# A change to a kernel

A Trainium2 kernel in raw Bass. Each change is traced through the code before it is run; then its result is given, and at the end why.

## The kernel

This version passes the check below. Parts that the changes do not touch are left out, as marked.

~~~python
import concourse.bass as bass
from concourse import mybir
from contextlib import ExitStack, contextmanager
F32 = mybir.dt.float32
F32R = mybir.dt.float32r
U8 = mybir.dt.uint8
ALU = mybir.AluOpType
ACT = mybir.ActivationFunctionType
AX = mybir.AxisListType
class Chain:
    def __init__(self, eng, sem):
        self.eng, self.sem, self.base, self.n = eng, sem, 1, 0
    def link(self, ins):
        self.n += 1
        ins.then_inc(self.sem, 1)
        self.eng.wait_ge(self.sem, self.base + self.n)
# ... lines 17 to 24 left out
class RoutingAhead:
    def __init__(self, nc, name, ctx, x_shape, router_t, bias, logits):
        B, M, D = x_shape
        P = 128
        KD, E = D // P, router_t.shape[1]
# ... lines 30 to 37 left out
    def load(self, eng):
        E = self.experts
# ... lines 40 to 42 left out
def perceiver_attention(nc, ctx_rows, ctx_cols, x_in, keep_mask, ln_cols, wq, wkv, wout,
                        ln_o_g, ln_o_b, gate, x_out, ahead):
    B, M, D = x_in.shape
    N = ctx_rows.shape[1]
    P = 128
    HD = 64
    INNER = wq.shape[1]
    PAIRS = INNER // P
    HALF = INNER // 2
    KD = D // P
    KEYS = N + M
    CT = (N + P - 1) // P
    FULL, REST = N // CT, N % CT
# ... lines 56 to 67 left out
    HB = B // 2
# ... lines 69 to 72 left out
    SCALE = HD ** -0.5
    QP = PAIRS // 2
    HM = HB * M
    with ExitStack() as ctx:
        def sb(name, shape, dt=F32, where=ctx):
            return where.enter_context(nc.sbuf_tensor("a_" + name, shape, dt))
        def ps(name, shape):
# ... lines 80 to 87 stand in the diff
        wv_hi = sb("wv_hi", [P, KD, INNER], F32R)
        wv_lo = sb("wv_lo", [P, KD, INNER], F32R)
        wout_sb = sb("wout_sb", [P, PAIRS, D])
        rows = sb("rows", [P, CT, D])
        kvin_hi = [sb("kvin_hi0", [P, KD, KEYS], F32R)]
        with ExitStack() as early:
            kvin_raw = [sb("kvin_raw0", [P, KD, KEYS], where=early)]
        kvin_lo = [sb("kvin_lo0", [P, KD, KEYS], F32R)]
        with ExitStack() as early:
            qs_hi = sb("qs_hi", [P, HB, PAIRS, M], F32R, where=early)
            qs_lo = sb("qs_lo", [P, HB, PAIRS, M], F32R, where=early)
        kvin_hi.append(sb("kvin_hi1", [P, KD, KEYS], F32R))
        with ExitStack() as early:
            kvin_raw.append(sb("kvin_raw1", [P, KD, KEYS], where=early))
# ... lines 102 to 115 stand in the diff
        mask_u8 = sb("mask_u8", [P, N], U8)
        mask_add = sb("mask_add", [P, KEYS])
        res = sb("res", [P, D])
        xn_t = sb("xn_t", [P, KD, M])
# ... lines 120 to 143 left out
        norm_dram = nc.dram_tensor("a_norm_dram", [B, N, 2], F32, kind="Internal").ap()
        spread_norm = rows[:, :, :].rearrange("p t d -> p (t d)")[:, 0:2 * N].rearrange("p (n s) -> p n s", s=2)
# ... lines 146 to 149 left out
        cols_loaded = sem("cols_loaded")
        o_gain_loaded = sem("o_gain_loaded")
        stage = [wout_sb[:, :, :].rearrange("p k n -> p (k n)")[:, INNER * n:INNER * n + INNER] for n in range(KD)]
        w_loaded = [sem(f"w_loaded{n}") for n in range(2 * KD)]
# ... lines 154 to 159 stand in the diff
        res_loaded = sem("res_loaded")
        res_done = sem("res_done")
        o_gain_done = sem("o_gain_done")
        x_stored = sem("x_stored")
        const_done = sem("const_done")
# ... lines 165 to 171 left out
        norm_loaded = sem("norm_loaded")
        ctx_loaded = sem("ctx_loaded")
        scaled_done = sem("scaled_done")
# ... lines 175 to 183 left out
        lt_hi_done = sem("lt_hi_done")
        lt_lo_done = sem("lt_lo_done")
        lt_stored = sem("lt_stored")
        lt_loaded = sem("lt_loaded")
# ... lines 188 to 194 stand in the diff
        vt_loaded = sem("vt_loaded")
        k_ready = sem("k_ready")
        k_hi_done = sem("k_hi_done")
        kv_free = [sem(f"kv_free{n}") for n in range(2)]
# ... lines 199 to 209 left out
        x_done = sem("x_done")
        xn_done = sem("xn_done")
        xt_ready = sem("xt_ready")
        routed = sem("routed")
# ... lines 214 to 219 stand in the diff
        GAINED = [[], [], [0], [1], [2, 3], [], [], []]
        SPLIT = [[], [], [], [0], [1], [2, 3], [], []]
        def extras(i, hp):
            own = OWN if i else FIRST_OWN
# ... lines 224 to 231 left out
        def turned(i, hp):
            return [j for j, at in ((i - 2, 1), (i - 1 if i == B - 1 else -1, 7)) if j >= 0 and hp == at]
        def led(i, hp):
            return [j for j, at in ((i - 2, 4),) if j >= 0 and hp == at]
# ... lines 236 to 249 left out
        for part in range(2):
            take(kv_use, ("k", 0, part))
        for i in range(B):
            for hp in range(PAIRS):
# ... lines 254 to 262 left out
                if n + 1 < PAIRS * B:
                    for part in range(2):
                        take(kv_use, ("k", n + 1, part))
# ... lines 266 to 285 left out
        def q_bank(u):
            ring = Q_RING[u]
            if ring in ("t", "o"):
                return t_ps if ring == "t" else o_ps
            n = int(ring[-1])
            return kv_ps[:, n, :] if ring[0] == "k" else l_bank(n)
# ... lines 292 to 300 left out
        def _(sp):
            def load_rows(b):
                sp.dma_start(rows[0:FULL, :, :], ctx_rows[b, 0:FULL * CT, :].rearrange("(t p) d -> p t d", p=FULL)).then_inc(rows_loaded, 16)
                sp.dma_start(rows[FULL:RP, 0:REST, :], ctx_rows[b, FULL * CT:N, :].rearrange("(p t) d -> p t d", t=REST)).then_inc(rows_loaded, 16)
            def load_context(b):
                sp.dma_start(kvin_raw[b % 2][:, :, 0:N], ctx_cols[b]).then_inc(ctx_loaded, 16)
            def store_norm(b):
                sp.wait_ge(norm_ready, b + 1)
                sp.dma_start(norm_dram[b, 0:FULL * CT, :].rearrange("(t p) s -> p t s", p=FULL), mean_var[0:FULL, 0:CT, :]).then_inc(norm_stored, 16)
                sp.dma_start(norm_dram[b, FULL * CT:N, :].rearrange("(p t) s -> p t s", t=REST), mean_var[FULL:RP, 0:REST, :]).then_inc(norm_stored, 16)
            def load_norm(b):
                sp.wait_ge(norm_stored, 32 * (b + 1))
                sp.dma_start(spread_norm, norm_dram[b:b + 1, 0:N, :].to_broadcast([P, N, 2])).then_inc(norm_loaded, 16)
            def load_mask(b):
                sp.dma_start(mask_u8[0:M, :], keep_mask[b, :].rearrange("(a n) -> a n", a=1).to_broadcast([M, N])).then_inc(mask_loaded, 16)
            def load_latents(b):
                if b == 0:
                    for dst, src in ((kvin_hi, lt_hi), (kvin_lo, lt_lo)):
                        sp.dma_start(dst[0][:, :, N:KEYS].bitcast(F32), src[:, :, 0:M].bitcast(F32)).then_inc(lt_loaded, 16)
                    return
                for dst, src in ((kvin_hi, lt_dram_hi), (kvin_lo, lt_dram_lo)):
                    for first, end, at in ((0, M, N),) if b % 2 == 0 else ((0, HD, KEYS - HD), (HD, M, N)):
                        sp.dma_start(dst[b % 2][:, :, at:at + end - first].bitcast(F32), src[:, :, M * b + first:M * b + end].rearrange("k p m -> p k m")).then_inc(lt_loaded, 16)
            def load_queries(b):
                sp.dma_start(q_hi[:, :, :].bitcast(F32), q_dram_hi[b]).then_inc(q_loaded, 16)
                sp.dma_start(q_lo[:, :, :].bitcast(F32), q_dram_lo[b]).then_inc(q_loaded, 16)
# ... lines 327 to 335 stand in the diff
            for h in range(2):
                for p in PARTS:
                    sp.dma_start(lat[p, HB * h:HB * h + HB, :], x_in[HB * h:HB * h + HB, p, :].rearrange("b p d -> p b d")).then_inc(l_loaded[h], 16)
            sp.dma_start(cols[:, :, :], ln_cols).then_inc(cols_loaded, 16)
            sp.dma_start(wq_sb[:, :, :], wq.rearrange("(k p) n -> p k n", p=P)).then_inc(wq_loaded, 16)
# ... lines 341 to 347 left out
            load_norm(0)
            for t, src in ((gain_o, ln_o_g), (bias_o, ln_o_b)):
                sp.dma_start(t[:, :], src.rearrange("(a n) -> a n", a=1).to_broadcast([P, D])).then_inc(o_gain_loaded, 16)
            sp.dma_start(tanh_g[:, :], gate.to_broadcast([P, 1])).then_inc(o_gain_loaded, 16)
# ... lines 352 to 372 stand in the diff
            wait_read(sp, *(("tail", u) for u in range(TAILS)))
            sp.dma_start(vt_dram.rearrange("u p d -> p u d"), wout_sb[:, :, :]).then_inc(vt_stored, 16)
            sp.wait_ge(vt_stored, 16)
            sp.dma_start(wout_sb[:, :, :], wout.rearrange("(k p) n -> p k n", p=P)).then_inc(wout_loaded, 16)
            sp.wait_ge(zero_v, 1)
            for b in range(B):
# ... lines 379 to 399 left out
                if b + 2 < B:
                    sp.wait_ge(scaled_done, KD * (b + 2))
# ... lines 402 to 412 left out
        def _(pool):
            pool.sem_inc(pool_chain, 1)
            own = Chain(pool, pool_chain)
            nc.gpsimd.memset(ident[:, :], 0.0).then_inc(const_done, 1)
            nc.gpsimd.memset(eps[:, :], EPS).then_inc(const_done, 1)
            pool.wait_ge(const_done, 1)
# ... lines 419 to 434 stand in the diff
            pool.wait_ge(o_gain_done, 2)
            def add_bias(b):
                pool.wait_ge(res_loaded, 16 * (b + 1))
                nc.gpsimd.tensor_tensor(res[0:M, :], res[0:M, :], bias_o[0:M, :], ALU.add).then_inc(res_done, 1)
            for b in range(B):
                if b + 1 < B:
                    scale(b + 1)
                add_bias(b)
        @block.scalar
        def _(act):
            act.wait_ge(const_done, 2)
            nc.scalar.activation(warm[:, :], eps[:, :], ACT.Sqrt, bias=eps[:, :])
            dev = [0]
            def deviations(first, end):
                dev[0] += 1
                act.wait_ge(var_done, dev[0])
                nc.scalar.activation(std[:, first:end], mean_var[:, first:end, 1], ACT.Sqrt, bias=eps[:, :]).then_inc(std_done, 1)
            def prepare(p, k):
                act.wait_ge(in_done, KD * p + k + 1)
                nc.scalar.activation(kvin_hi[p % 2][:, k, 0:N], kvin_raw[p % 2][:, k, 0:N], ACT.Copy).then_inc(in_hi_done, 1)
# ... lines 455 to 462 stand in the diff
                half, t = divmod(v, END)
                n = KROWS[t]
                act.wait_ge(v_ready, TAILS + VS * i + v + 1)
                if v == 0 and i == 0:
# ... lines 467 to 469 left out
                nc.scalar.activation(v_sb[0:n, half, t, :], kv_bank("v", i, v)[0:n, 0:HALF], ACT.Copy).then_inc(kv_sem("v", i, v), 1)
            def tail_values(u):
                act.wait_ge(v_ready, u + 1)
                nc.scalar.activation(wout_sb[:, u, :], kv_bank("tail", u), ACT.Copy).then_inc(kv_sem("tail", u), 1)
            def keys(n, part):
                c, w = PART[part]
                act.wait_ge(k_ready, 2 * n + part + 1)
                if n:
                    act.wait_ge(s_ready, 2 * n)
                nc.scalar.activation(k_hi[:, c:c + w], kv_bank("k", n, part)[:, 0:w], ACT.Copy).then_inc(k_hi_done, 1)
            def move_t(n, x):
# ... lines 481 to 484 left out
                nc.scalar.activation(probs_t[:, x, M * a:M * b], turned_bank(x, 0), ACT.Copy).then_inc(ta_done, 1)
            def move_next(b):
# ... lines 487 to 489 left out
                nc.scalar.activation(xn_t[:, :, :], turn_bank(b).rearrange("p (k q) -> p k q", q=P)[:, :, 0:M], ACT.Copy).then_inc(turn_sem(b), 1)
            def exponent(n, x):
                act.wait_ge(max_done, 2 * n + x + 1)
                nc.scalar.activation(probs[0:M, x, 0:KEYS], probs[0:M, x, 0:KEYS], ACT.Exp, scale=-1.0,
                                     bias=neg_max[0:M, x:x + 1], accum_out=row_sum[0:M, x:x + 1]).then_inc(exp_done, 1)
            def weights(n):
                act.wait_ge(w_loaded[n], 16)
                if n >= KD:
                    act.wait_ge(q_ready, 2 * PAIRS)
                nc.scalar.activation((wk_hi, wv_hi)[n // KD][:, n % KD, :], stage[n % KD], ACT.Copy).then_inc(w_hi_done, 1)
            def high_latents(h):
                for k in range(KD):
                    act.wait_ge(lat_t_done, KD * h + k + 1)
                    nc.scalar.activation(lt_hi[:, k, HM * h:HM * h + HM], lat_t[:, k, HM * h:HM * h + HM], ACT.Copy).then_inc(lt_hi_done, 1)
            def latent_deviations(h):
                b = slice(HB * h, HB * h + HB)
                for step in range(2):
                    act.wait_ge(l_var_done, 2 * h + step + 1)
                    nc.scalar.activation(l_std[0:M, b], l_mean_var[0:M, b, 1] if step == 0 else l_var[0:M, b], ACT.Sqrt, bias=eps[0:M, :]).then_inc(l_std_done, 1)
            def turned_latents(h):
                for k in range(KD):
                    u = KD * h + k
# ... lines 512 to 540 stand in the diff
            keys(0, 0)
            keys(0, 1)
            weights(2 * KD - 1)
            act.wait_ge(o_gain_loaded, 48)
            nc.scalar.activation(tanh_g[:, :], tanh_g[:, :], ACT.Tanh).then_inc(tanh_done, 1)
            for i in range(B):
                for hp in range(PAIRS):
# ... lines 548 to 560 left out
                    if i + 1 < B:
                        for k in SPLIT[hp]:
                            prepare(i + 1, k)
# ... lines 564 to 572 left out
                    for kind, *at in extras(i, hp):
                        {"v": values, "tail": tail_values}[kind](*at)
# ... lines 575 to 585 left out
        def _(pe):
            def three(out, hi_l, lo_l, hi_r, lo_r, first, last):
                nc.tensor.matmul(out, hi_l, hi_r, start=first, stop=False)
                nc.tensor.matmul(out, hi_l, lo_r, start=False, stop=False)
                return nc.tensor.matmul(out, lo_l, hi_r, start=False, stop=last)
# ... lines 591 to 596 left out
            def queries(u):
                h, m = divmod(u, PAIRS)
                pe.wait_ge(lat_t_done, KD * (h + 1))
                pe.wait_ge(wq_loaded, 16)
                if Q_RING[u][0] == "s":
# ... lines 602 to 609 stand in the diff
                n = KROWS[t]
                if half == 0:
                    pe.wait_ge(in_lo_done, KD * (i + 1))
                    if t >= CT - 1:
# ... lines 614 to 616 left out
                r = slice(KFROM[t], KFROM[t] + n)
                c = slice(HALF * half, HALF * half + HALF)
                for k in range(KD):
                    ins = three(out, kvin_hi[i % 2][:, k, r], kvin_lo[i % 2][:, k, r], wv_hi[:, k, c], wv_lo[:, k, c], k == 0, k == KD - 1)
                ins.then_inc(v_ready, 1)
            def tail_values(u):
                pair, half = divmod(u, 2)
                both = slice(M * (2 * pair + 1) - HD, M * (2 * pair + 1) + HD)
                wait_kv("tail", u)
                c = slice(HALF * half, HALF * half + HALF)
                for k in range(KD):
                    ins = three(kv_bank("tail", u), lt_hi[:, k, both], lt_lo[:, k, both], wv_hi[:, k, c], wv_lo[:, k, c], k == 0, k == KD - 1)
                ins.then_inc(v_ready, 1)
            def keys(n, part, ks):
                i, hp = divmod(n, PAIRS)
                c, w = PART[part]
                m = slice(P * hp, P * hp + P)
                if ks[0] == 0:
                    if hp == 0:
                        pe.wait_ge(in_lo_done, KD * (i + 1))
                        if part:
                            pe.wait_ge(lt_loaded, 32 * (i + 1) + 32 * ((i + 1) // 2))
                    if n == 0:
                        pe.wait_ge(q_lo_done, 2 * PAIRS - 1 + part)
                    wait_kv("k", n, part)
                for k in ks:
                    ins = three(kv_bank("k", n, part)[:, 0:w], wk_hi[:, k, m], wk_lo[:, k, m], kvin_hi[i % 2][:, k, c:c + w], kvin_lo[i % 2][:, k, c:c + w],
# ... lines 644 to 646 left out
            def scores(n):
# ... lines 648 to 653 left out
                for c, w in PART:
                    for step, (q, k) in enumerate(((q_hi, k_hi), (q_hi, k_lo), (q_lo, k_hi))):
# ... lines 656 to 660 left out
            def transposes(n, x):
                pe.wait_ge(p_done, 2 * n + x + 1)
                for r in range(2):
# ... lines 664 to 668 left out
                    for t in range(a, b):
                        ins = nc.tensor.transpose(turned_bank(x, r)[:, M * (t - a):M * (t - a) + M], probs[0:M, x, KFROM[t]:KFROM[t] + P], ident[0:M, 0:M])
                    ins.then_inc(t_ready, 1)
            def attend(n):
                i, hp = divmod(n, PAIRS)
                half = hp // QP
                pe.wait_ge(ta_done, 2 * n + 2)
                pe.wait_ge(tb_done, 2 * n + 2)
                if hp % QP == 0:
# ... lines 678 to 680 left out
                for t in range(KT):
                    for x in range(2):
                        c = HD * (2 * (hp % QP) + x)
# ... lines 684 to 725 left out
            def turn_latents(h):
                pe.wait_ge(l_norm_done, HB * (h + 1))
# ... lines 728 to 734 left out
            pe.wait_ge(const_done, 3)
# ... lines 736 to 784 left out
        def _(dve):
            dve.sem_inc(chain, 1)
# ... lines 787 to 807 left out
            def gained(p, k):
                dve.wait_ge(scaled_done, KD * p + k + 1)
                x = kvin_raw[p % 2][:, k, 0:N]
                nc.vector.tensor_scalar(x, x, cols[:, 0, k:k + 1], cols[:, 1, k:k + 1], ALU.mult, ALU.add).then_inc(in_done, 1)
            def prepare(p, k):
                dve.wait_ge(in_hi_done, KD * p + k + 1)
                nc.vector.tensor_tensor(kvin_lo[p % 2][:, k, 0:N], kvin_raw[p % 2][:, k, 0:N], kvin_hi[p % 2][:, k, 0:N].bitcast(F32), ALU.subtract).then_inc(in_lo_done, 1)
            def mask(i):
                dve.wait_ge(mask_loaded, 16 * (i + 1))
                nc.vector.tensor_scalar(mask_add[0:M, 0:N], mask_u8[0:M, :], 1.0, FAR, ALU.subtract, ALU.mult).then_inc(mask_done, 1)
                dve.wait_ge(mask_done, i + 1)
            def queries(u):
                dve.wait_ge(q_hi_done, u + 1)
                src = q_bank(u)[:, 0:HM].rearrange("p (b q) -> p b q", q=M)
                m = u % PAIRS
                nc.vector.scalar_tensor_tensor(qs_lo[:, :, m, :], src, SCALE, qs_hi[:, :, m, :].bitcast(F32), ALU.mult, ALU.subtract).then_inc(q_lo_done, 1)
            def keys(n, part):
                c, w = PART[part]
                dve.wait_ge(k_hi_done, 2 * n + part + 1)
                nc.vector.tensor_tensor(k_lo[:, c:c + w], kv_bank("k", n, part)[:, 0:w], k_hi[:, c:c + w].bitcast(F32),
                                        ALU.subtract).then_inc(kv_sem("k", n, part), 1)
            def maximum(n, x):
# ... lines 830 to 832 left out
                nc.vector.tensor_tensor_reduce(out=probs[0:M, x, 0:KEYS], in0=s_ps[0:M, x, 0:KEYS], in1=mask_add[0:M, :], scale=-1.0,
                                               scalar=3.0e38, op0=ALU.add, op1=ALU.min, accum_out=neg_max[0:M, x:x + 1]).then_inc(max_done, 1)
            def divide(n, x):
                dve.wait_ge(exp_done, 2 * n + x + 1)
                own.link(nc.vector.reciprocal(row_inv[0:M, x:x + 1], row_sum[0:M, x:x + 1]))
                nc.vector.tensor_scalar(probs[0:M, x, 0:KEYS], probs[0:M, x, 0:KEYS], row_inv[0:M, x:x + 1], None, ALU.mult).then_inc(p_done, 1)
# ... lines 839 to 863 left out
            def finish(i):
                y = y_bank(i) if i == B - 1 else tail
                own.link(nc.vector.scalar_tensor_tensor(tail[0:M, :], y[0:M, :], mean_var[0:M, OUT, 0:1], gain_o[0:M, :], ALU.subtract, ALU.mult))
                if i == B - 1:
                    dve.sem_inc(kv_sem("y", i), 1)
                dve.wait_ge(res_done, i + 1)
                nc.vector.scalar_tensor_tensor(tail[0:M, :], tail[0:M, :], rstd[0:M, OUT:OUT + 1], res[0:M, :], ALU.mult, ALU.add).then_inc(x_done, 1)
# ... lines 871 to 876 left out
            def normalise_next(b):
                if b < B - 1:
                    dve.wait_ge(x_stored, 16 * b + 16)
                nc.vector.tensor_scalar(normal_of(b), tail[0:M, :], mean_var[0:M, NEXT_IN, 0:1], rstd[0:M, NEXT_IN:NEXT_IN + 1],
                                        ALU.subtract, ALU.mult).then_inc(xn_done, 1)
# ... lines 882 to 886 left out
            def weights(n):
                dve.wait_ge(w_hi_done, n + 1)
                hi, lo = ((wk_hi, wk_lo), (wv_hi, wv_lo))[n // KD]
                nc.vector.tensor_tensor(lo[:, n % KD, :], stage[n % KD], hi[:, n % KD, :].bitcast(F32), ALU.subtract).then_inc(w_lo_done, 1)
            def low_latents(h):
                for k in range(KD):
                    dve.wait_ge(lt_hi_done, KD * h + k + 1)
                    at = (slice(0, P), k, slice(HM * h, HM * h + HM))
                    nc.vector.tensor_tensor(lt_lo[at], lat_t[at], lt_hi[at].bitcast(F32), ALU.subtract).then_inc(lt_lo_done, 1)
            def latents(h):
                b = slice(HB * h, HB * h + HB)
                dve.wait_ge(l_loaded[h], 32)
                for j in range(HB * h, HB * h + HB):
                    ins = nc.vector.bn_stats(l_stats[0:M, j, :], lat[0:M, j, :])
                own.link(ins)
                for j in range(HB * h, HB * h + HB):
# ... lines 903 to 906 left out
                own.link(nc.vector.tensor_tensor(l_var[0:M, b], l_mean_var[0:M, b, 1], l_rstd[0:M, b], ALU.mult))
                nc.vector.tensor_tensor(l_var[0:M, b], l_var[0:M, b], l_rstd[0:M, b], ALU.mult).then_inc(l_var_done, 1)
                dve.wait_ge(l_std_done, 2 * h + 2)
                own.link(nc.vector.reciprocal(l_std[0:M, b], l_std[0:M, b]))
                own.link(nc.vector.tensor_tensor(l_rstd[0:M, b], l_rstd[0:M, b], l_std[0:M, b], ALU.mult))
# ... lines 912 to 942 stand in the diff
            keys(0, 0)
            keys(0, 1)
            weights(2 * KD - 1)
            dve.wait_ge(const_done, 6)
            def gain_output():
                dve.wait_ge(tanh_done, 1)
                dve.wait_ge(o_gain_loaded, 48)
                for t in (gain_o, bias_o):
                    nc.vector.tensor_scalar(t[:, :], t[:, :], tanh_g[:, 0:1], None, ALU.mult).then_inc(o_gain_done, 1)
            for i in range(B):
                for hp in range(PAIRS):
# ... lines 954 to 993 left out
                    if i + 1 < B:
                        for k in SPLIT[hp]:
                            prepare(i + 1, k)
                        for k in GAINED[hp]:
                            gained(i + 1, k)
# ... lines 999 to 1016 left out
def three(nc, out, left_hi, left_lo, right_hi, right_lo, start, stop):
    nc.tensor.matmul(out, left_hi, right_hi, start=start, stop=False)
    nc.tensor.matmul(out, left_hi, right_lo, start=False, stop=False)
    return nc.tensor.matmul(out, left_lo, right_hi, start=False, stop=stop)
# ... lines 1021 to 1027 left out
class ExpertTensors:
    def __init__(self, nc, name, ctx, B, tokens, D, E, core, last):
        P = 128
        KD, FG = D // P, HIDDEN // E
        def sb(n, shape, dt=F32, where=ctx):
            return where.enter_context(nc.sbuf_tensor(f"{name}_{n}", shape, dt))
# ... lines 1034 to 1049 left out
def gated_experts(nc, name, x_in, routing, pieces, gate, gates, y_pairs, x_out, core, tensors=None, ahead=None, handed=None):
    B, M, D = x_in.shape
    P = 128
    T = B * M
    PAD = B // 2
    KD = D // P
    E = routing.experts
# ... lines 1057 to 1075 left out
    with ExitStack() as ctx:
        def sb(n, shape, dt=F32, where=ctx):
            return where.enter_context(nc.sbuf_tensor(f"{name}_{n}", shape, dt))
        def sem(n):
            return nc.alloc_semaphore(f"{name}_{n}")
# ... lines 1081 to 1101 left out
        HEIGHT = [min(P, T - P * t) for t in range(TILES)]
# ... lines 1103 to 1117 left out
        before, starts_of = (cut(E, E) for _ in range(2))
# ... lines 1119 to 1129 left out
        count, start, end = cut(E), cut(E), cut(E)
# ... lines 1131 to 1133 left out
        H, HT_T, Y = 0, 2, 4
# ... lines 1135 to 1144 left out
        const_done = sem("const_done")
# ... lines 1146 to 1218 left out
        def _(sp):
# ... lines 1220 to 1298 left out
            for t in range(TILES):
                sp.wait_ge(x_done[t], 1)
                row, end = P * t, P * t + HEIGHT[t]
# ... lines 1302 to 1310 left out
        def _(pool):
            for q in range(2):
                pool.sem_inc(wlo_pool[q], LOW0)
            nc.gpsimd.memset(before, 1.0).then_inc(const_done, 1)
            nc.gpsimd.memset(earlier, 1.0).then_inc(const_done, 1)
            nc.gpsimd.memset(ones, 1.0).then_inc(const_done, 1)
            pool.wait_ge(const_done, 3)
            nc.gpsimd.affine_select(out=before, in_=before, compare_op=ALU.is_gt, fill=0.0, base=0,
                                    pattern=[[1, E], [-1, E]], channel_multiplier=0).then_inc(const_done, 1)
            nc.gpsimd.affine_select(out=earlier, in_=earlier, compare_op=ALU.is_gt, fill=0.0, base=0,
                                    pattern=[[1, P]], channel_multiplier=-1).then_inc(const_done, 1)
            for n in range(4):
                nc.gpsimd.memset(sums[n][:, 0:PAD, :], 0.0).then_inc(const_done, 1)
            nc.gpsimd.memset(table[:, :], 0.0).then_inc(const_done, 1)
            nc.gpsimd.memset(ident[:, :], 0.0).then_inc(const_done, 1)
            pool.wait_ge(const_done, 11)
            nc.gpsimd.affine_select(out=ident[:, :], in_=ident[:, :], compare_op=ALU.not_equal, fill=1.0, base=0,
                                    pattern=[[-1, P]], channel_multiplier=1).then_inc(const_done, 1)
            def low_weights(q, first, end):
                for n in range(first, end):
                    g, c = divmod(n, PIECES)
                    if not by_dve(g, c):
                        pool.wait_ge(whi_done[q], n + 1)
                        nc.gpsimd.tensor_tensor(split_dst(wab_lo, wy_lo, c), raw_of(q, n),
                                                split_dst(wab_hi, wy_hi, c).bitcast(F32), ALU.subtract).then_inc(wlo_pool[q], 1)
# ... lines 1336 to 1360 left out
            if handed is not None:
                pool.sem_inc(handed.tail_done, 1)
# ... lines 1363 to 1368 left out
        def _(act):
            def split(q, g, c):
                n = PIECES * g + c
                wait_raw(act, q, n)
                nc.scalar.activation(split_dst(wab_hi, wy_hi, c), raw_of(q, n), ACT.Copy).then_inc(whi_done[q], 1)
# ... lines 1374 to 1377 left out
            def move_tokens(q, s):
                act.wait_ge(st_ready[q], s + 1)
                nc.scalar.activation(x_hi[:, s, :, :], token_bank(s).rearrange("p (k q) -> p k q", q=P), ACT.Copy).then_inc(xhi_done[q], 1)
            def high_hidden(q, g, s):
                act.wait_ge(t_ready[q], SIZE[q] * g + s + 1)
                nc.scalar.activation(ht_hi[:, s, :, :], banks[:, HT_T + s % 2, 0:FG].rearrange("p (f t) -> p f t", t=P),
                                     ACT.Copy).then_inc(hi_done[q], 1)
# ... lines 1385 to 1406 left out
            act.wait_ge(const_done, 11)
# ... lines 1408 to 1428 left out
            for t in HELPED:
                n = HEIGHT[t]
                act.wait_ge(y_loaded[t], 16)
                nc.scalar.activation(y_got[0:n, t, 1, :], y_got[0:n, t, 1, :], ACT.Copy, scale=by_tile[0:n, t, 1:2]).then_inc(y_scaled, 1)
        @block.tensor
        def _(pe):
            pe.wait_ge(const_done, 5)
# ... lines 1436 to 1454 left out
            pe.wait_ge(const_done, 12)
# ... lines 1456 to 1544 left out
        def _(dve):
            dve.sem_inc(chain, 1)
            for q in range(2):
                dve.sem_inc(h_done[q], H0)
                dve.sem_inc(lo_done[q], LO0)
                dve.sem_inc(add_done[q], ADD0)
                dve.sem_inc(wlo_dve[q], LOW0)
            own = Chain(dve, chain)
            dve.wait_ge(const_done, 4)
# ... lines 1554 to 1563 left out
            nc.vector.tensor_tensor(p_exp[0:M, :, :], logits[0:M, :, :], l_max[0:M, :].unsqueeze(2).to_broadcast([M, B, E]), ALU.subtract).then_inc(shift_done, 1)
# ... lines 1565 to 1574 left out
            dve.wait_ge(const_done, 9)
# ... lines 1576 to 1614 left out
            def split(q, g, c):
                n = PIECES * g + c
                dve.wait_ge(whi_done[q], n + 1)
                nc.vector.tensor_tensor(split_dst(wab_lo, wy_lo, c), raw_of(q, n), split_dst(wab_hi, wy_hi, c).bitcast(F32),
                                        ALU.subtract).then_inc(wlo_dve[q], 1)
# ... lines 1620 to 1626 left out
            nc.vector.tensor_copy(expert[:, SLOTS:SLOTS + 1], end[0:1, E - 1:E]).then_inc(expert_done, 1)
            def low_tokens(q, s):
                dve.wait_ge(xhi_done[q], s + 1)
                nc.vector.tensor_tensor(x_lo[:, s, :, :], token_bank(s).rearrange("p (k q) -> p k q", q=P),
                                        x_hi[:, s, :, :].bitcast(F32), ALU.subtract).then_inc(xlo_done[q], 1)
            def low_hidden(q, g, s):
                dve.wait_ge(hi_done[q], SIZE[q] * g + s + 1)
                nc.vector.tensor_tensor(ht_lo[:, s, :, :], banks[:, HT_T + s % 2, 0:FG].rearrange("p (f t) -> p f t", t=P),
                                        ht_hi[:, s, :, :].bitcast(F32), ALU.subtract).then_inc(lo_done[q], 1)
# ... lines 1636 to 1643 left out
            def group(q, g, turning):
                size = SIZE[q]
                for s in range(size):
                    n = size * g + s
                    dve.wait_ge(s_done[q], n + 1)
                    nc.vector.tensor_tensor(h_sb[:, s % 2, :], h_sb[:, s % 2, :], banks[:, H + s % 2, FG:2 * FG], ALU.mult).then_inc(h_done[q], 1)
# ... lines 1650 to 1678 left out
            dve.sem_inc(gates_done, 1)
# ... lines 1680 to 1704 left out
class ContextAhead:
    def __init__(self, nc, ctx, over, batches, tokens, ctx_pieces, wk_t, wv_t):
        self.ctx_pieces, self.wk_t, self.wv_t = ctx_pieces, wk_t, wv_t
        KD, P, self.width = ctx_pieces.shape[1:]
        W = wk_t.shape[2]
        PIECE = KD * self.width
        def sb(n, shape, dt=F32, where=ctx):
            return where.enter_context(nc.sbuf_tensor("ahead_" + n, shape, dt))
# ... lines 1713 to 1746 left out
    def load_part(self, eng, c, part):
        KD = self.ctx_pieces.shape[1]
        n = KD // self.PARTS[c]
        to = self.flat[c][:, n * self.width * part:n * self.width * (part + 1)] if c < 3 else self.last[part]
        eng.dma_start(to.rearrange("p (k n) -> p k n", n=self.width),
                      self.ctx_pieces[c, n * part:n * part + n].rearrange("k p n -> p k n")).then_inc(self.piece_loaded[c], 16)
    def load_piece(self, eng, c):
        for part in range(self.PARTS[c]):
            self.load_part(eng, c, part)
class SumsAhead:
    RING = 4
    def __init__(self, nc, ctx, ahead, rows_at, x_in, y_pairs, core):
        B, M, D = x_in.shape
        P = 128
        self.core, self.x_in, self.y_pairs, self.M = core, x_in, y_pairs, M
        self.y_got = ctx.enter_context(nc.sbuf_tensor("sums_y_got", [P, self.RING, TOP, D], F32))
        self.x_mid, self.rows_at = ahead.x_mid, rows_at
        ahead.last.append(ctx.enter_context(nc.sbuf_tensor("sums_piece3_end", [P, B * D], F32))[:, 0:ahead.last[0].shape[1]])
# ... lines 1765 to 1776 left out
        M = self.M
# ... lines 1778 to 1781 left out
def strided_attention(nc, x_in, y_pairs, gates, ahead, sums, wq_t, bias_qkv, wo_t, bo, gate, x_out, routing):
    B, M, D = x_in.shape
    P = 128
    H = 16
    HD = D // H
    KD = D // P
    QH = P // HD
    HH = H // 2
    T = B * M
    HT = T // 2
    HB = B // 2
    BJ = ahead.width // QH
    J = BJ // B
# ... lines 1795 to 1797 left out
    SCALE = HD ** -0.5
    with ExitStack() as ctx:
        def sb(n, shape, dt=F32, where=ctx):
            return where.enter_context(nc.sbuf_tensor("g_" + n, shape, dt))
        def sem(n):
            return nc.alloc_semaphore("g_" + n)
# ... lines 1804 to 1810 left out
        wq_lo, wq_hi = (sb(n, [P, KD, D], F32R) for n in ("wq_lo", "wq_hi"))
# ... lines 1812 to 1830 left out
        probs = ahead.flat[2][:, KD * T:KD * T + 2 * H * J].rearrange("p (u n) -> p u n", u=2)
# ... lines 1832 to 1841 left out
        wq_loaded = sem("wq_loaded")
        wo_loaded = sem("wo_loaded")
        const_done = sem("const_done")
# ... lines 1845 to 1853 left out
        wq_hi_done = sem("wq_hi_done")
        wq_lo_done = sem("wq_lo_done")
# ... lines 1856 to 1863 left out
        q_ready = sem("q_ready")
# ... lines 1865 to 1885 left out
        EQUAL = ((0, 1), (2, 3), (4, 5, 6, 7))
# ... lines 1887 to 1903 left out
        def _(sp):
# ... lines 1905 to 1909 left out
            sp.dma_start(wq_raw[:, :, :], wq_t).then_inc(wq_loaded, 16)
# ... lines 1911 to 1918 left out
            def store_normal(group):
                for b in group:
                    sp.wait_ge(next_norm, b + 1)
                    sp.dma_start(routing.xn_dram[M * b:M * b + M, :], x_next[b // HB][0:M, b % HB, :]).then_inc(routing.stored, 16)
# ... lines 1923 to 1933 left out
        def _(pool):
            nc.gpsimd.memset(ident[:, :], 0.0).then_inc(const_done, 1)
            nc.gpsimd.memset(eps[:, :], EPS).then_inc(const_done, 1)
            pool.wait_ge(const_done, 2)
            nc.gpsimd.affine_select(out=ident[:, :], in_=ident[:, :], compare_op=ALU.not_equal, fill=1.0, base=0,
                                    pattern=[[-1, P]], channel_multiplier=1).then_inc(const_done, 1)
# ... lines 1940 to 1945 left out
        def _(act):
            act.wait_ge(bias_loaded, 16)
            nc.scalar.activation(q_bias[:, :], bias[:, 0, :], ACT.Copy, scale=SCALE).then_inc(q_bias_done, 1)
# ... lines 1949 to 1962 left out
            def move_tokens(b):
                act.wait_ge(xt_ready, b + 1)
                nc.scalar.activation(xn_hi[:, :, M * b:M * b + M], fill_bank("x", b).rearrange("p (k q) -> p k q", q=P)[:, :, 0:M],
                                     ACT.Copy).then_inc(xhi_done, 1)
            def move_queries(n):
                h, m = divmod(n, KD)
                act.wait_ge(q_ready, n + 1)
                nc.scalar.activation(q_t[h][m], fill_bank("q", n)[:, 0:HT], ACT.Identity, bias=q_bias[:, m:m + 1],
                                     scale=SCALE).then_inc(fill_free("q", n), 1)
# ... lines 1972 to 1974 left out
            act.wait_ge(const_done, 2)
# ... lines 1976 to 1979 left out
            act.wait_ge(wq_loaded, 16)
            for k in range(KD):
                nc.scalar.activation(wq_hi[:, k, :], wq_raw[:, k, :], ACT.Copy).then_inc(wq_hi_done, 1)
# ... lines 1983 to 1992 left out
            def high_output_weights(k):
                if k == 0:
                    act.wait_ge(wo_loaded, 16)
                nc.scalar.activation(wo_hi[:, k, :], wo_raw[:, k, :], ACT.Copy).then_inc(wo_hi_done, 1)
# ... lines 1997 to 2006 left out
            def element(b):
# ... lines 2008 to 2010 left out
                nc.scalar.activation(v_nat[0:J, b, :], banks[0:J, VN + b % 4, :], ACT.Copy).then_inc(vn_done, 1)
            def exponent(n):
                act.wait_ge(sub_done, n + 1)
                nc.scalar.activation(probs[0:M, n % 2, :], probs[0:M, n % 2, :], ACT.Exp).then_inc(exp_done, 1)
            def move_t(n, r):
# ... lines 2016 to 2018 left out
                nc.scalar.activation(probs_t[n % 2][0:J, 4 * M * r:4 * M * r + 4 * M], banks[0:J, TP + r % 2, 0:4 * M], ACT.Copy).then_inc(t_done, 1)
# ... lines 2020 to 2023 left out
            def move_next(b):
                act.wait_ge(next_turned, b + 1)
                nc.scalar.activation(next_t[b], banks[:, b % 3, :].rearrange("p (k q) -> p k q", q=P)[:, :, 0:M], ACT.Copy).then_inc(next_moved, 1)
# ... lines 2027 to 2032 left out
            for n in range(B):
# ... lines 2034 to 2038 left out
                nc.scalar.activation(xn_hi[:, :, M * n:M * n + M], banks[:, O, 0:KD * M].rearrange("p (k q) -> p k q", q=M),
                                     ACT.Copy).then_inc(ohi_done, 1)
# ... lines 2041 to 2052 left out
        def _(pe):
# ... lines 2054 to 2073 left out
            def queries(n):
                h, m = divmod(n, KD)
                wait_bank("q", n)
                t = slice(HT * h, HT * h + HT)
                c = slice(P * m, P * m + P)
                for k in range(KD):
                    ins = three(nc, fill_bank("q", n)[:, 0:HT], wq_hi[:, k, c], wq_lo[:, k, c], xn_hi[:, k, t], xn_lo[:, k, t] if h else first_lo[:, k, :],
                                k == 0, k == KD - 1)
                ins.then_inc(q_ready, 1)
# ... lines 2083 to 2105 left out
            def scores(n):
                if n >= 2:
                    pe.wait_ge(sub_done, n - 1)
                for c in range(KD):
                    at = QH * J * (c % 2)
# ... lines 2111 to 2146 left out
            def route_next(b):
# ... lines 2148 to 2150 left out
                E = routing.experts
# ... lines 2152 to 2184 left out
        def _(dve):
# ... lines 2186 to 2200 left out
            def normalise(g):
                at = slice(EQUAL[g][0], EQUAL[g][-1] + 1)
# ... lines 2203 to 2267 left out
            def next_normal(g):
                group = GROUPS[g]
                at = slice(group[0], group[-1] + 1)
# ... lines 2271 to 2304 left out
def flamingo_layers(nc, x, ctx_1024, a_ctx_t, mask_BxS2_bk0, g_xattn, g_ffn,
# ... lines 2306 to 2309 left out
    B, M, D = x.shape
    P = 128
# ... lines 2312 to 2342 left out
def weight_pieces(np, w_a, w_b, w_y):
    E, D, F = w_a.shape
    P = 128
    KD, FG = D // P, HIDDEN // E
# ... lines 2347 to 2351 left out
def context_pieces(np, rows, heads, together):
    B, N, D = rows.shape
    P = 128
    J, C = N // heads, heads // together
# ... lines 2356 to 2384 left out
~~~

## The check

Each version is built for the chip and then run in the instruction-level simulator with its race detector on. The run must end, and the outputs must be finite and agree with the reference within bounds. A version can fail by a data race, a semaphore race, a deadlock, NaN or inf, wrong values, a read of memory that it has not written, or a refusal by the build. The simulator fills memory that was never written with NaN and refuses most reads of bytes that still belong to an earlier tile.

## Change 1, to the kernel above

~~~diff
--- before.py
+++ after.py
@@ -80,8 +80,12 @@
             return ctx.enter_context(nc.psum_tensor("a_" + name, shape, F32))
         def sem(name):
             return nc.alloc_semaphore("a_" + name)
+        with ExitStack() as early:
+            lat = sb("lat", [P, B, D], where=early)
         wk_hi = sb("wk_hi", [P, KD, INNER], F32R)
         wk_lo = sb("wk_lo", [P, KD, INNER], F32R)
+        with ExitStack() as early:
+            wq_lo = sb("wq_lo", [P, KD, INNER], F32R, where=early)
         with ExitStack() as early:
             wq_sb = sb("wq_sb", [P, KD, INNER], where=early)
             lat_t = sb("lat_t", [P, KD, B * M], where=early)
@@ -102,14 +106,13 @@
         kvin_lo.append(sb("kvin_lo1", [P, KD, KEYS], F32R))
         k_hi = sb("k_hi", [P, KEYS], F32R)
         k_lo = sb("k_lo", [P, KEYS], F32R)
-        with ExitStack() as early:
-            lat = sb("lat", [P, B, D], where=early)
+        q_hi = sb("q_hi", [P, PAIRS, M], F32R)
+        q_lo = sb("q_lo", [P, PAIRS, M], F32R)
         with ExitStack() as early:
             lt_hi = sb("lt_hi", [P, KD, B * M], F32R, where=early)
             lt_lo = sb("lt_lo", [P, KD, B * M], F32R, where=early)
+            wq_hi = sb("wq_hi", [P, KD, INNER], F32R, where=early)
         v_sb = sb("v_sb", [P, 2, KT, HALF])
-        q_hi = sb("q_hi", [P, PAIRS, M], F32R)
-        q_lo = sb("q_lo", [P, PAIRS, M], F32R)
         probs = sb("probs", [P, 2, KT * P])
         probs_t = sb("probs_t", [P, 2, KT * M])
         out_t = sb("out_t", [P, PAIRS, M])
@@ -154,6 +157,9 @@
         w_hi_done = sem("w_hi_done")
         w_lo_done = sem("w_lo_done")
         wq_loaded = sem("wq_loaded")
+        wq_hi_done = sem("wq_hi_done")
+        wq_lo_done = sem("wq_lo_done")
+        first_scaled = sem("first_scaled")
         wout_loaded = sem("wout_loaded")
         rows_loaded = sem("rows_loaded")
         mask_loaded = sem("mask_loaded")
@@ -188,7 +194,7 @@
         q_ready = sem("q_ready")
         q_hi_done = sem("q_hi_done")
         q_lo_done = sem("q_lo_done")
-        q_stored = sem("q_stored")
+        q_stored = [sem(f"q_stored{part}") for part in range(2)]
         q_loaded = sem("q_loaded")
         v_ready = sem("v_ready")
         vt_stored = sem("vt_stored")
@@ -214,6 +220,9 @@
         chain = sem("chain")
         pool_chain = sem("pool_chain")
         halves = (slice(0, HD), slice(HD, P))
+        WHOLE = 4
+        QW_ORDER = [*range(WHOLE, PAIRS), *range(WHOLE)]
+        POOL_SCALES = 3
         OWN = [2, 1, 1, 1, 1, 2, 0, 0]
         FIRST_OWN = [4, 3, 2, 1, 1, 1, 0, 0]
         NEXT = [0, 0, 0, 0, 0, 0, 2, 2]
@@ -327,9 +336,10 @@
             def load_weights(n):
                 k, half = n % KD, n // KD
                 sp.dma_start(stage[k], wkv[P * k:P * k + P, INNER * half:INNER * half + INNER]).then_inc(w_loaded[n], 16)
-            def store_queries(h):
+            def store_queries(h, part):
+                m = slice(QP * part, QP * part + QP)
                 for dst, src in ((q_dram_hi, qs_hi), (q_dram_lo, qs_lo)):
-                    sp.dma_start(dst[HB * h:HB * h + HB].rearrange("b p h m -> p b h m"), src[:, :, :, :].bitcast(F32)).then_inc(q_stored, 16)
+                    sp.dma_start(dst[HB * h:HB * h + HB, :, m, :].rearrange("b p h m -> p b h m"), src[:, :, m, :].bitcast(F32)).then_inc(q_stored[part], 16)
             def store_normal(b):
                 sp.wait_ge(xn_done, b + 1)
                 sp.dma_start(ahead.xn_dram[M * b:M * b + M, :], normal_of(b)).then_inc(ahead.stored, 16)
@@ -352,21 +362,27 @@
             ahead.load(sp)
             sp.wait_ge(lt_lo_done, KD)
             load_latents(0)
+            sp.wait_ge(q_lo_done, QP)
+            store_queries(0, 0)
             for n in range(KD, 2 * KD):
                 sp.wait_ge(w_lo_done, n - KD + 1)
                 load_weights(n)
-            sp.wait_ge(q_lo_done, PAIRS)
-            store_queries(0)
+                if n == 2 * KD - 2:
+                    sp.wait_ge(q_lo_done, PAIRS)
+                    store_queries(0, 1)
             sp.wait_ge(scaled_done, KD)
             load_rows(1)
-            sp.wait_ge(q_stored, 32)
+            for part in range(2):
+                sp.wait_ge(q_stored[part], 32)
             load_queries(0)
             sp.wait_ge(lt_lo_done, 2 * KD)
             for dst, src in ((lt_dram_hi, lt_hi), (lt_dram_lo, lt_lo)):
                 sp.dma_start(dst.rearrange("k p m -> p k m"), src[:, :, :].bitcast(F32)).then_inc(lt_stored, 16)
-            sp.wait_ge(q_lo_done, 2 * PAIRS)
-            store_queries(1)
-            sp.wait_ge(q_stored, 64)
+            for part in range(2):
+                sp.wait_ge(q_lo_done, PAIRS + QP * part + QP)
+                store_queries(1, part)
+            for part in range(2):
+                sp.wait_ge(q_stored[part], 64)
             sp.wait_ge(lt_stored, 32)
             load_latents(1)
             load_context(1)
@@ -419,16 +435,20 @@
             nc.gpsimd.affine_select(out=ident[:, :], in_=ident[:, :], compare_op=ALU.not_equal, fill=1.0, base=0,
                                     pattern=[[-1, P]], channel_multiplier=1).then_inc(const_done, 1)
             nc.gpsimd.memset(mean_var[:, :, :], 1.0).then_inc(const_done, 1)
-            nc.gpsimd.memset(probs[:, :, :], 0.0).then_inc(const_done, 1)
             nc.gpsimd.memset(mask_add[:, :], 0.0).then_inc(const_done, 1)
-            def scale(p):
+            def scale(p, end=KD):
                 pool.wait_ge(ctx_loaded, 16 * (p + 1))
                 pool.wait_ge(norm_loaded, 16 * (p + 1))
-                for k in range(KD):
+                for k in range(end):
                     x = kvin_raw[p % 2][:, k, 0:N]
                     own.link(nc.gpsimd.tensor_tensor(x, x, spread_norm[:, :, 0], ALU.subtract))
                     nc.gpsimd.tensor_tensor(x, x, spread_norm[:, :, 1], ALU.mult).then_inc(scaled_done, 1)
-            scale(0)
+            scale(0, POOL_SCALES)
+            pool.wait_ge(scaled_done, POOL_SCALES)
+            pool.wait_ge(first_scaled, KD - POOL_SCALES)
+            pool.sem_inc(scaled_done, KD - POOL_SCALES)
+            pool.wait_ge(q_ready, 2 * PAIRS)
+            nc.gpsimd.memset(probs[:, :, :], 0.0).then_inc(const_done, 1)
             pool.wait_ge(lt_stored, 32)
             pool.wait_ge(v_ready, TAILS)
             nc.gpsimd.memset(v_sb[:, :, END - 1:KT, :], 0.0).then_inc(zero_v, 1)
@@ -455,8 +475,8 @@
             def queries(u):
                 h, m = divmod(u, PAIRS)
                 act.wait_ge(q_ready, u + 1)
-                if u == PAIRS:
-                    act.wait_ge(q_stored, 32)
+                if u >= PAIRS and m % QP == 0:
+                    act.wait_ge(q_stored[m // QP], 32)
                 nc.scalar.activation(qs_hi[:, :, m, :], q_bank(u)[:, 0:HM].rearrange("p (b q) -> p b q", q=M), ACT.Copy,
                                      scale=SCALE).then_inc(q_hi_done, 1)
             def values(i, v):
@@ -512,29 +532,44 @@
                     act.wait_ge(l_tr_done, u + 1)
                     nc.scalar.activation(lat_t[:, k, HM * h:HM * h + HM], l_bank(u)[:, 0:HM], ACT.Identity, scale=cols[:, 2, k:k + 1],
                                          bias=cols[:, 3, k:k + 1]).then_inc(lat_t_done, 1)
+            def query_weights(m):
+                c = slice(P * m, P * m + P)
+                act.wait_ge(wq_loaded, 16)
+                nc.scalar.activation(wq_hi[:, :, c], wq_sb[:, :, c], ACT.Copy).then_inc(wq_hi_done, 1)
             latent_deviations(0)
             act.wait_ge(cols_loaded, 16)
             turned_latents(0)
             latent_deviations(1)
+            high_latents(0)
+            for m in range(WHOLE, PAIRS):
+                query_weights(m)
             queries(0)
             queries(1)
             turned_latents(1)
             deviations(0, CT)
-            high_latents(0)
             queries(2)
+            high_latents(1)
+            queries(3)
+            for m in range(WHOLE):
+                query_weights(m)
+            queries(4)
             weights(0)
-            queries(3)
+            queries(5)
             weights(1)
-            high_latents(1)
-            queries(4)
+            queries(6)
             weights(2)
-            queries(5)
+            queries(7)
             weights(3)
-            queries(6)
-            queries(7)
-            for k in range(KD):
-                prepare(0, k)
-            for u in range(PAIRS, 2 * PAIRS):
+            queries(8)
+            prepare(0, 0)
+            queries(9)
+            queries(10)
+            prepare(0, 1)
+            queries(11)
+            queries(12)
+            prepare(0, 2)
+            prepare(0, 3)
+            for u in range(13, 2 * PAIRS):
                 queries(u)
             for n in range(KD, 2 * KD - 1):
                 weights(n)
@@ -602,8 +637,15 @@
                     pe.wait_ge(lat_t_done, 2 * KD)
                 if q_before(u) is not None:
                     pe.wait_ge(q_lo_done, q_before(u) + 1)
+                c, at = slice(P * m, P * m + P), slice(HM * h, HM * h + HM)
+                if u >= WHOLE:
+                    pe.wait_ge(lt_lo_done, KD * (h + 1))
+                    pe.wait_ge(wq_lo_done, QW_ORDER.index(m) + 1)
                 for k in range(KD):
-                    ins = nc.tensor.matmul(q_bank(u)[:, 0:HM], wq_sb[:, k, P * m:P * m + P], lat_t[:, k, HM * h:HM * h + HM], start=(k == 0), stop=(k == KD - 1))
+                    if u < WHOLE:
+                        ins = nc.tensor.matmul(q_bank(u)[:, 0:HM], wq_sb[:, k, c], lat_t[:, k, at], start=(k == 0), stop=(k == KD - 1))
+                    else:
+                        ins = three(q_bank(u)[:, 0:HM], wq_hi[:, k, c], wq_lo[:, k, c], lt_hi[:, k, at], lt_lo[:, k, at], k == 0, k == KD - 1)
                 ins.then_inc(q_ready, 1)
             def values(i, v):
                 half, t = divmod(v, END)
@@ -912,31 +954,59 @@
                 for j in range(HB * h, HB * h + HB):
                     nc.vector.tensor_scalar(lat[0:M, j, :], lat[0:M, j, :], l_mean_var[0:M, j, 0:1], l_rstd[0:M, j:j + 1],
                                             ALU.subtract, ALU.mult).then_inc(l_norm_done, 1)
+            def query_weights(m):
+                c = slice(P * m, P * m + P)
+                dve.wait_ge(wq_hi_done, QW_ORDER.index(m) + 1)
+                if m < WHOLE:
+                    dve.wait_ge(q_ready, m + 1)
+                nc.vector.tensor_tensor(wq_lo[:, :, c], wq_sb[:, :, c], wq_hi[:, :, c].bitcast(F32), ALU.subtract).then_inc(wq_lo_done, 1)
+            def scale_first(k):
+                dve.wait_ge(ctx_loaded, 16)
+                dve.wait_ge(norm_loaded, 16)
+                x = kvin_raw[0][:, k, 0:N]
+                own.link(nc.vector.tensor_tensor(x, x, spread_norm[:, :, 0], ALU.subtract))
+                nc.vector.tensor_tensor(x, x, spread_norm[:, :, 1], ALU.mult).then_inc(first_scaled, 1)
             latents(0)
             latents(1)
+            low_latents(0)
+            for m in range(WHOLE, PAIRS):
+                query_weights(m)
             dve.wait_ge(const_done, 4)
             moments(0, range(CT)).then_inc(var_done, 1)
             queries(0)
             queries(1)
             spread_rows()
-            low_latents(0)
             queries(2)
+            low_latents(1)
+            queries(3)
+            for m in range(WHOLE):
+                query_weights(m)
+            queries(4)
             weights(0)
-            queries(3)
+            queries(5)
             weights(1)
-            low_latents(1)
-            queries(4)
+            queries(6)
             weights(2)
-            queries(5)
+            queries(7)
             weights(3)
-            queries(6)
-            queries(7)
+            for k in range(POOL_SCALES, KD):
+                scale_first(k)
             dve.wait_ge(cols_loaded, 16)
-            for k in range(KD):
-                gained(0, k)
-            for k in range(KD):
-                prepare(0, k)
-            for u in range(PAIRS, 2 * PAIRS):
+            gained(0, 0)
+            queries(8)
+            queries(9)
+            gained(0, 1)
+            queries(10)
+            prepare(0, 0)
+            queries(11)
+            gained(0, 2)
+            prepare(0, 1)
+            queries(12)
+            dve.wait_ge(first_scaled, KD - POOL_SCALES)
+            gained(0, 3)
+            prepare(0, 2)
+            prepare(0, 3)
+            for u in range(13, 2 * PAIRS):
                 queries(u)
             for n in range(KD, 2 * KD - 1):
                 weights(n)
~~~

### Trace

1. Hunks in order.
- SBUF: `lat` moves under `wk_hi`. `wq_lo` is a short-lived tile after `wk_lo`. `q_hi`/`q_lo` move to after `k_lo`. `wq_hi` joins `lt_hi`/`lt_lo` under `v_sb` and what follows.
- Semaphores: `wq_hi_done`, `wq_lo_done` and `first_scaled` are new; `q_stored` becomes two.
- Constants: `WHOLE=4`, `QW_ORDER=[4,5,6,7,0,1,2,3]`, `POOL_SCALES=3`.
- SP: query stores are split by pair half, with new waits.
- Pool: the `probs` memset is late; Pool scales k=0..2, then adds 1 to `scaled_done`.
- ACT: `query_weights`, a new order, and `q_stored` waits at m=0 and m=4.
- PE: queries from u=4 use three F32R products.
- DVE: `query_weights`, `scale_first`, and a new order.

2. Sizes. `FIRST_OWN` has 8 entries, so PAIRS=8. `GAINED` names k 0..3, so KD=4; PAIRS=8 gives QP=4. INNER=1024, D=512. `wout_sb[:, u, :]` and the tail pairs suggest B=8. Each [P,KD,INNER] tile is 16384 bytes. `lat` is 8*512*4 = 16384 bytes, exactly `wk_hi`.

3. Is `lat` still live when `wk_hi` is written? The first writer is ACT `weights(0)`. It comes after `turned_latents(1)`, which waits `l_tr_done` up to 8, so PE has read all of `lat`. Those reads waited on `l_norm_done`. Closed.

4. `wq_lo` closes its stack just before `wq_sb` opens one, so both start at the same address with the same shape. Does writing `wq_lo` destroy `wq_sb` too soon? DVE writes column block m from the same block of `wq_sb`, an exact in-place overlap. For m=4..7 the other reader is ACT, closed by `dve.wait_ge(wq_hi_done, QW_ORDER.index(m) + 1)`. For m=0..3 PE reads `wq_sb` whole at u=m, closed by `if m < WHOLE: dve.wait_ge(q_ready, m + 1)`. At u=4..7 and u=8..15 only hi and lo are read. u=4 waits `wq_lo_done` 1, u=7 waits 4, u=8 (m=0) waits 5, u=11 waits 8. The counts match the DVE order 4..7,0..3.

5. `wv_hi`/`wv_lo` cover `wq_sb`/`lat_t`. `weights(n)` for n>=4 waits `q_ready` 16, which stands behind every PE read of `wq_lo` and `lat_t`. DVE's `wv_lo` write follows `w_hi_done`. `lat_t` is read by DVE `low_latents(1)` earlier on DVE, and PE's use implies `lt_lo_done` 8. Ordered.

6. What lies over `wq_hi`? The short-lived group is 256M + 16384 bytes long. The later tiles are `v_sb` 4096*KT, `probs` 1024*KT, `probs_t` 8*M*KT, `out_t` 32*M, then `mask_u8` and `mask_add`. `mask_add` is still cleared early, so the group must end before it. M and KT are not printed. `OWN` plus `NEXT` is 8+4=12, and `FIRST_OWN` is 12, which points to VS=12 and END=6. The memset of `END - 1:KT` then fits KT=7. With KT=7, `mask_u8` starts at 35840+88M against 16384+256M, clear up to M=115. With KT=6 it would be clear only up to M=81. The printed lines do not settle this; the likely geometry is clear.

7. Does the `probs` memset strike `lt_lo`? Before the change `q_hi` stood right after `v_sb`, and `load_queries(0)` wrote it before `lt_stored` was issued. For that order to be race free, 256M <= 4096*KT, so `lt_*` lies wholly under `v_sb`. `probs` can meet only `wq_hi`, whose PE reads end at `q_ready` 16. The memset waits for that, and DVE's and ACT's accesses precede those matmuls through `wq_lo_done`. The bound also gives M<=112 for KT=7, which supports step 6. `v_sb` is cleared after `lt_stored` 32 and `v_ready` TAILS.

8. New place of `q_hi`: it starts at least 40*KEYS bytes after the start of `qs_hi`; `qs_hi` plus `qs_lo` take 256M. With KEYS above 704 that is at least 28160 bytes, against 28672 at M=112 in the extreme, where KEYS would be larger (above 768 for KT=7, so 30720). `load_queries(0)` does not touch live staging bytes.

9. Staging reuse. ACT at u=8 waits `q_stored[0]` 32 and at u=12 `q_stored[1]` 32; each store issues two DMAs of 16, so 32 is the full count. DVE's `qs_lo` write follows `q_hi_done`, behind those waits. `store_queries(1, part)` is issued only after `q_lo_done` 12 or 16, after ACT has passed its 32 waits, so the increments cannot mix. `load_context(1)` follows both 64 waits.

10. Scaling. Pool handles k=0..2 and DVE k=3 of `kvin_raw[0]`, disjoint. Pool waits `scaled_done` 3 and `first_scaled` 1, then adds 1. SP's `load_rows(1)`, which overwrites `spread_norm`, waits `scaled_done` 4, hence after DVE's reads. `gained(0, 3)` waits 4 and `first_scaled` 1. `scale(1)` starts from 4, as before. Two inputs on DVE are SBUF and start at partition 0.

11. Could the orders deadlock? ACT: high_latents(0), weights 4..7, q0,q1; DVE: low_latents(0), weights 4..7, const 4, q0,q1. ACT q2, high(1), q3, weights 0..3 matches DVE q2, low(1), q3, weights 0..3. Middle: q8 needs SP's store(0,0), which needs only `q_lo_done` 4. The store(0,1) comes after `w_lo_done` 3 and `q_lo_done` 8, all before `scale_first` on DVE. Then DVE gained0,q8,q9,gained1,q10,prepare0,q11,gained2,prepare1,q12,gained3,prepare2,3 against ACT q8,prepare0,q9,q10,prepare1,q11,q12,prepare2,3: each wait has its partner earlier. `norm_loaded` needs the moments and `spread_rows`, earlier on DVE. PE's full order is left out, but its added waits are met by what DVE issues before its q4.

12. `const_done`: ident, eps, select, mean_var make 4; `mask_add` 5, `probs` 6. DVE waits 6 after every query, and Pool's wait needs only `q_ready` 16, so no cycle.

13. Operands: `wq_hi`, `wq_lo`, `lt_hi`, `lt_lo` are F32R and written as such by ACT or DVE. `three` starts once at k=0 and stops at k=3 in one bank, as the Trainium skill's PSUM page requires for a group. Three products keep values near fp32.

14. Weighing: no fault follows from the printed lines. The riskiest access is the in-place `wq_lo` over `wq_sb`, closed by the `q_ready` wait; the open doubt is how far `wq_hi` reaches towards `mask_add`. The forecast is a pass.

Verdict before the run: it passes the check (chance of passing: 79 in 100).

### Result

The version passed the check. It also gave the right result on a Trainium2 chip.

## Why change 1 passed

A near version failed with a semaphore race:

~~~text
SemaphoreRace: DVE (I-9023) waits for semaphore $137 a_scaled_done >= 3, which can be met by Pool (I-320) (incremented it to 3) and also by Pool (I-322) (incremented it to 4): on hardware the wait may pass after either.
~~~

From that version to this one:

~~~diff
--- before.py
+++ after.py
@@ -445,4 +445,5 @@
                     nc.gpsimd.tensor_tensor(x, x, spread_norm[:, :, 1], ALU.mult).then_inc(scaled_done, 1)
             scale(0, POOL_SCALES)
+            pool.wait_ge(scaled_done, POOL_SCALES)
             pool.wait_ge(first_scaled, KD - POOL_SCALES)
             pool.sem_inc(scaled_done, KD - POOL_SCALES)
~~~

The weakest spot is the shared counter `scaled_done`. Pool scales k=0, 1 and 2, each multiply adding 1 on completion, and DVE scales k=3, counting on `first_scaled`. Pool then adds the missing 1 with `pool.sem_inc(scaled_done, KD - POOL_SCALES)`. `pool.wait_ge(first_scaled, KD - POOL_SCALES)` orders that addition only behind DVE's k=3 work, not behind Pool's last multiply.

Without `pool.wait_ge(scaled_done, POOL_SCALES)` the standalone addition could land while the k=2 multiply is in flight. The value 3 could then mean two multiplies plus the addition. DVE's `gained(0, 2)`, which waits `scaled_done` >= 3, could read an unfinished `kvin_raw[0][:, 2, 0:N]`. The near version's message names two Pool increments, to 3 and to 4, that can meet a DVE wait for 3. That wait is likely the one in `gained(0, 2)`.

The added wait holds the addition until 3 has been reached by the three multiplies, so only the fourth step belongs to `sem_inc`. `gained(0, 3)` waits for 4 and DVE also waits on `first_scaled`. The deciding rule comes from the message. The Trainium skill's PSUM page supports it: the sequencer only waits for earlier instructions to be dispatched, so a sequencer increment behind neither a wait for their completion nor a drain is no completion signal. The stale read itself was not run.

The trace in hindsight. The forecast was right. Step 10 stands at the deciding place: it records that Pool "waits `scaled_done` 3 and `first_scaled` 1, then adds 1", and the counts recompute. It never asks what the first of these waits prevents, and step 14 names the in-place `wq_lo` over `wq_sb` as the riskiest access instead. Steps 2, 6, 7 and 8 rest partly on shapes left out or inferred (B, M, KT, KEYS), and step 7 also on the earlier version being race free. Step 11 leaves PE's full order unseen. The pass settles the open doubt about `wq_hi` reaching `mask_add` for the tested shapes, and the PE order in the simulator.

To carry over. When part of a counted series moves to another engine and a standalone `sem_inc` makes up the count, check that it is held until the issuing engine's own counted instructions have completed, or until the waits that do not count it have passed, not only until the other engine's instructions have completed.
